# A change to a kernel

A Trainium2 kernel in raw Bass. Each change is traced through the code before it is run; then its result is given, and at the end why.

## The inputs

From the reference program:

~~~python
kernel_name = 'mk_gnn_preln_d2_gnn_r8_7c23f2'
~~~

The reference program's inputs, by name, type and shape:

~~~text
x: float32 [1250, 512]
src: int32 [20000]
dst: int32 [20000]
edge_attr_64: float32 [20000, 64]
L0_gnn_eps: float32 []
L0_gnn_W1: float32 [512, 1024]
L0_gnn_b1: float32 [1024]
L0_gnn_g1: float32 [1024]
L0_gnn_be1: float32 [1024]
L0_gnn_W2: float32 [1024, 512]
L0_gnn_b2: float32 [512]
L0_gnn_g2: float32 [512]
L0_gnn_be2: float32 [512]
L1_gnn_W1: float32 [1088, 512]
L1_gnn_b1: float32 [512]
L1_gnn_W2: float32 [512, 512]
L1_gnn_b2: float32 [512]
L1_gnn_W3: float32 [1024, 512]
L1_gnn_b3: float32 [512]
L1_gnn_W4: float32 [512, 512]
L1_gnn_b4: float32 [512]
L1_gnn_gamma: float32 [512]
L1_gnn_beta: float32 [512]
~~~

## The kernel

This version passes the check below. Parts that the changes do not touch are left out, as marked.

~~~python
from contextlib import ExitStack
import concourse.bass as bass
from concourse import mybir
ALU = mybir.AluOpType
ACT = mybir.ActivationFunctionType
F32 = mybir.dt.float32
F32R = mybir.dt.float32r
I32 = mybir.dt.int32
AX = mybir.AxisListType
P = 128
NODES, DIM, HID0, EDGE_DIM = 1250, 512, 1024, 64
EDGES = 20000
NT = -(-NODES // P)
NP = NT * P
KD = DIM // P
KH = HID0 // P
GROUP = 4
RING = 4
TILES = -(-EDGES // (GROUP * RING * P)) * GROUP * RING
GROUPS = TILES // GROUP
# ... lines 21 to 23 left out
PW = 2 * P
EDGE_PAIRS = -(-EDGES // PW)
LAST = (EDGE_PAIRS - 1) // 2
SLOTS = 4
# ... lines 28 to 35 stand in the diff
CB1, CG1, CBE1, CB2, CG2, CBE2, CB3 = 0, 8, 16, 24, 28, 32, 36
NCOLS = 40
ROW_B1, ROW_B2, ROW_B4, ROW_GAMMA, ROW_BETA = range(5)
def gnn_kernel(nc, x, src_cols, dst_cols, dst_rows, edge_attr_t, eps, cols, rows, w01, w02,
               w1, w2, w3, w4, out):
    ctx = ExitStack()
    with ctx:
        place = [nc.sbuf_base + (-nc.sbuf_base) % 64]
        def sb(name, shape, dt=F32, at=None):
            size = 4
            for n in shape[1:]:
                size *= n
            if at is None:
                at = place[0]
                place[0] += size + (-size) % 32
            return nc.alloc_sbuf_tensor_at(name, shape, dt, offset=at), at + size + (-size) % 32
        X, _ = sb("x_nodes", [P, NT, DIM])
        h_at = place[0]
        H, agg_at = sb("h_nodes", [P, NT, DIM])
        AGG, _ = sb("agg_nodes", [P, NT, DIM])
        t1_at = place[0]
        T1, _ = sb("act_t", [P, KD, NP])
        h1t_at = place[0]
        H1T, _ = sb("hidden_t", [P, KH, NP])
        wa_at = place[0]
        WA, wb_at = sb("weights_a", [P, 2 * KD, DIM])
        WB, w2_at = sb("weights_b", [P, 2 * KD, DIM])
        WA0 = WA[:, :, :].rearrange("p (k h) n -> p k (h n)", k=KD)
        UPAIRS = KD // 2
        W2_HI, _ = sb("w2_hi", [P, KD, DIM], F32R)
        W2_LO, _ = sb("w2_lo", [P, KD, DIM], F32R)
# ... lines 67 to 74 stand in the diff
        DST, _ = sb("dst", [P, TILES], I32)
        REL_G, _ = sb("dst_in_group", [P, TILES])
        REL_P, _ = sb("dst_in_pair", [P, TILES])
        FROM_LOW, _ = sb("from_low", [P, PAIRS + GROUPS])
# ... lines 79 to 86 stand in the diff
        MV, _ = sb("bn_mean_var", [P, KH, 2])
        LN_MV, _ = sb("ln_mean_var", [P, NT, 2])
        NBIAS, _ = sb("ln_bias", [P, NT])
        RSTD, _ = sb("rstd", [P, NT])
        TMP, _ = sb("tmp", [P, 5, NT])
        SCALE, _ = sb("bn_scale", [P, KH])
        SHIFT, _ = sb("bn_shift", [P, KH])
        EPS1, _ = sb("eps1", [P, 1])
        CONST, _ = sb("consts", [P, 2])
        PLACE, _ = sb("partition", [P, 1])
        iota_at = place[0]
        IOTA, _ = sb("iota", [P, NP])
        W4, at = sb("w4", [P, KD, DIM], at=iota_at)
        XWORK_0, at = sb("mish3_work_0", [P, 2, BW], at=at)
        XWORK_1, _ = sb("mish3_work_1", [P, 2, BW], at=b2_at)
        XWORK = (XWORK_0[:, :, :], XWORK_1[:, :, :])
        assert max(place[0], at) <= nc.sbuf_usable_end
        ROWS0, at = sb("gather_h", [P, RING, GROUP, DIM], at=t1_at)
        HOT0, at = sb("onehot_0", [P, RING, GROUP, P], at=at)
        DST_P, at = sb("dst_pairs", [PAIRS, 2 * P], I32, at=at)
        DST_G, at = sb("dst_groups", [GROUPS, GROUP * P], I32, at=at)
        RNG_P, at = sb("range_pairs", [PAIRS, R_WORDS], I32, at=at)
        RNG_G, at = sb("range_groups", [GROUPS, R_WORDS], I32, at=at)
        LOHI, at = sb("lowest_highest", [P, 2, 2], I32, at=at)
        MULTI, at = sb("past_window", [P, 2, 1], I32, at=at)
        RANGES_I, at = sb("ranges_int", [P, PAIRS + GROUPS, R_WORDS], I32, at=at)
        RANGES, at = sb("ranges", [P, PAIRS + GROUPS, R_WORDS], at=at)
        WINDOW, at = sb("in_window", [P, PAIRS + GROUPS], at=at)
        DSTF, at = sb("dst_f", [P, TILES], at=at)
        NEXT_P, at = sb("in_next_p", [P, TILES], at=at)
        NEXT_G, at = sb("in_next_g", [P, TILES], at=at)
        assert at <= h1t_at + 4 * KH * NP
        W2_RAW, WE_RAW = AGG[:, 0:KD, :], AGG[:, KD, :]
        W01_LO, _ = sb("w01_lo", [P, KD, HID0], F32R, at=wa_at)
        W01_HI, at = sb("w01_hi", [P, KD, HID0], F32R, at=w2_at)
        assert at <= w2_end
        W02_LO, _ = sb("w02_lo", [P, KH, DIM], F32R, at=wb_at)
        W02_HI, at = sb("w02_hi", [P, KH, DIM], F32R, at=agg_at)
        assert at <= t1_at
        Z0_HI, _ = sb("z0_t_hi", [P, KD, NP], F32R, at=t1_at)
        Z0_LO, _ = sb("z0_t_lo", [P, KD, NP], F32R, at=h_at)
        H1_LO, _ = sb("hidden_lo", [P, KH, NP], F32R, at=h1t_at)
        H1_HIGHS = [sb(f"hidden_hi_{n}", [P, KH // 2, NP], F32R, at=at)[0] for n, at in enumerate((h_at, w2_at))]
# ... lines 130 to 132 left out
        HT_HI, _ = sb("h_t_hi", [P, KD, NP], F32R, at=t1_at)
        HT_LO, _ = sb("h_t_lo", [P, KD, NP], F32R, at=h1t_at + 4 * KD * NP)
        W1_LO, _ = sb("w1_lo", [P, 2 * KD, DIM], F32R, at=wa_at)
        W1_HI, _ = sb("w1_hi", [P, 2 * KD, DIM], F32R, at=wb_at)
        PST, _ = sb("p_stage", [P, NT, DIM], at=h1t_at)
        EA, at = sb("mish1_work", [P, KD, PW], at=t1_at)
# ... lines 139 to 144 stand in the diff
        AT_R, at = sb("edge_attr_parts", [P, 2, PW], F32R, at=at)
# ... lines 146 to 151 stand in the diff
        AG_HI, _ = sb("agg_t_hi", [P, KD, NP], F32R, at=h1t_at + 4 * KD * NP)
        AG_LO, at = sb("agg_t_lo", [P, KD, NP], F32R, at=w2_at)
        assert at <= w2_end
        W3_HI, _ = sb("w3_hi", [P, 2 * KD, DIM], F32R, at=wa_at)
        W3_LO, _ = sb("w3_lo", [P, 2 * KD, DIM], F32R, at=wb_at)
        UT, _ = sb("u_t", [P, KD, NP], at=agg_at)
        BANKS = ctx.enter_context(nc.psum_tensor("banks", [P, 8, 512], F32))
        Z1, SEG, Z2 = BANKS[:, 0:2, :], BANKS[:, 2:4, :], BANKS[:, 4:8, :]
        TR = BANKS[:, 0:4, :]
        Z1v = Z1[:, :, :].rearrange("p b (c e) -> p (b c) e", c=2)
# ... lines 162 to 165 left out
        def sem(name):
            return ctx.enter_context(nc.semaphore(name))
        idx_in, small_in, w01_in, w02_in = (sem(n) for n in ("idx_in", "small_in", "w01_in", "w02_in"))
        x_in = [sem(f"x_in{g}") for g in range(LG)]
        split_in, w1_in, w3_in, w4_in = (sem(n) for n in ("split_in", "w1_in", "w3_in", "w4_in"))
        range_out, range_in, ranges_in, range_ready = (sem(n) for n in
            ("range_out", "range_in", "ranges_in", "range_ready"))
        pool_const, dve_const, dve_chain = (sem(n) for n in ("pool_const", "dve_const", "dve_chain"))
# ... lines 174 to 179 left out
        gat1 = [sem(f"gathered1_{j}") for j in range(SLOTS)]
        hot_ready, seg_done, agg_done = sem("hot_ready"), sem("seg_done"), sem("agg_done")
        xhot_ready, xseg_done, xagg_done = sem("xhot_ready"), sem("xseg_done"), sem("xagg_done")
        tr_done = sem("tr_done")
        w3_hi, w3_lo, ag_hi, ag_lo, hn_hi, hn_lo = (sem(n) for n in
            ("w3_hi_made", "w3_lo_made", "ag_hi_made", "ag_lo_made", "hn_hi_made", "hn_lo_made"))
        mm_done, mm_moved = sem("mm_done"), sem("mm_moved")
        bn_ready, bn_applied = sem("bn_ready"), sem("bn_applied")
        w01_hi, w01_lo, w02_hi, w02_lo, w1_hi, w1_lo = (sem(n) for n in
            ("w01_hi_made", "w01_lo_made", "w02_hi_made", "w02_lo_made", "w1_hi_made", "w1_lo_made"))
        z0_hi, z0_lo, h1_hi, h1_lo, ht_hi, ht_lo = (sem(n) for n in
            ("z0_hi_made", "z0_lo_made", "h1_hi_made", "h1_lo_made", "ht_hi_made", "ht_lo_made"))
# ... lines 192 to 202 stand in the diff
            ("y_done", "y_moved", "out_ready", "out_stored"))
# ... lines 204 to 209 stand in the diff
        VAR_LN2 = VAR_BN2 + KD
        VAR_LN3 = VAR_LN2 + LG
        SUMS0, SUMS1 = 1, GROUPS + 2
        XBANK = 4
        MM_1 = 0
        FREE = 4
# ... lines 216 to 280 left out
        def _(pool):
# ... lines 282 to 316 left out
            nc.gpsimd.tensor_copy(W02_HI[:, :, :], WB[:, :, :]).then_inc(w02_hi, 1)
            pool.wait_ge(w02_hi, 1)
            nc.gpsimd.tensor_tensor(W02_LO[:, :, :], WB[:, :, :], W02_HI[:, :, :].bitcast(F32), ALU.subtract).then_inc(w02_lo, 1)
            pool.wait_ge(w1_hi, 1)
            nc.gpsimd.tensor_tensor(W1_LO[:, :, :], WA[:, :, :], W1_HI[:, :, :].bitcast(F32), ALU.subtract).then_inc(w1_lo, 1)
            pool.wait_ge(agg_done, SUMS0 + GROUPS)
            def gather_p(i, j):
                s = SLOTS * i + j
# ... lines 325 to 331 stand in the diff
                pool.wait_ge(idx_copied, copied)
                for k in range(2):
                    nc.gpsimd.indirect_dma_start(
                        GP[:, 2 * j + k, :], None, p_tab[:, :],
                        bass.IndirectOffsetOnAxis(ap=IDX[:, j, k:k + 1], axis=0)).then_inc(gat1[j], 16)
            def gather_q(i, j):
                p_rows = reached(0, 64 * i + 32)
                pool.wait_ge(q_stored, TABLE_STORED)
                pool.wait_ge(gat1[j], p_rows)
                for k in range(2):
                    nc.gpsimd.indirect_dma_start(
                        GP[:, 2 * j + k, :], None, q_tab[:, :],
                        bass.IndirectOffsetOnAxis(ap=IDX[:, j, 2 + k:3 + k], axis=0),
                        compute_op=ALU.add).then_inc(gat1[j], 16)
            for j in range(SLOTS):
                gather_p(0, j)
            for j in range(SLOTS - 1):
                gather_q(0, j)
            def gathers(i, slots):
                for j in range(slots):
                    gather_p(i, j)
                    gather_q(i - (j == 0), (j - 1) % SLOTS)
            with pool.Fori(1, EDGE_PAIRS // SLOTS) as i:
# ... lines 355 to 360 stand in the diff
            pe.reg_mov(extras, 1)
            more = pe.alloc_register("pe_more")
            def load_extra(row):
                pe.load(more, range_words(row, R_EXTRA, 1))
                return pe.snap(more, min_val=0, max_val=NT - 1)
            def segment_sum(bank, hots, rows):
# ... lines 367 to 379 stand in the diff
                return [ROWS0[:, g, j, :] for j in range(GROUP)]
            def segment0(i, g):
                n = RING * i + g
                pe.wait_ge(gat0[g], 16 * GROUP * (i + 1))
                pe.wait_ge(hot_ready, n + 1)
                segment_sum(BANKS[:, g, :], [HOT0[:, g, j, :] for j in range(GROUP)], rows0(g)).then_inc(seg_done, 1)
            def groups0(i, last):
                for g in range(RING):
# ... lines 388 to 394 stand in the diff
            groups0(GROUPS // RING - 1, True)
            freed = []
            def transposes(source, ready, count, moved, base, back=False):
                for nt in range(NT):
                    n = len(freed)
                    pe.wait_ge(ready, count(nt))
                    if n >= 4:
                        pe.wait_ge(*freed[n - 4])
                    for c in range(KD):
                        view = source[:, c, nt * P:(nt + 1) * P] if back else source[:, nt, c * P:(c + 1) * P]
                        mm = pe.transpose(TR[:, n % 4, c * P:(c + 1) * P], view, IDENT[:, :])
                    mm.then_inc(tr_done, 1)
                    freed.append((moved, base + nt + 1))
            def product_t(base, weights, acts, kn, on, ready, count):
                def terms(k, o, b):
                    bank = Z2[:, bass.ds(b, 1), 0:BW].rearrange("p o n -> p (o n)")
                    nodes = bass.ds(b * BW, BW)
                    for n, (w, a) in enumerate(((0, 1), (1, 0), (0, 0))):
                        mm = pe.matmul(bank, weights[w][:, k, o * P:(o + 1) * P], acts[a](k)[:, nodes],
# ... lines 414 to 440 left out
            for part, moved, base in ((0, mm_moved, FREE + MM_PQ), (1, q_moved, 0)):
                for nt in range(NT):
# ... lines 443 to 445 left out
                    for k in range(KD):
                        for a, w in ((HT_LO, W1_HI), (HT_HI, W1_LO), (HT_HI, W1_HI)):
                            mm = pe.matmul(Z2[:, 2 * part + nt % 2, :], a[:, k, nt * P:(nt + 1) * P], w[:, KD * part + k, :],
                                           start=(k == 0 and a is HT_LO), stop=(k == KD - 1 and a is HT_HI and w is W1_HI))
# ... lines 450 to 520 stand in the diff
            transposes(H, h_ready, lambda nt: 2 * NT, hn_lo, 0)
            pe.wait_ge(w3_lo, KD)
            pe.wait_ge(ag_lo, NT)
            pe.wait_ge(hn_lo, NT)
            with pe.Fori(0, BLOCKS) as b:
                for o in range(KD):
                    pe.wait_ge(u_ready, UPAIRS * b + o // 2 + 1)
                    for k in range(2 * KD):
                        high, low = (HN_HI, HN_LO) if k < KD else (AG_HI, AG_LO)
                        for n, (w, a) in enumerate(((W3_HI, low), (W3_LO, high), (W3_HI, high))):
                            mm = pe.matmul(Z2[:, o, 0:BW], w[:, k, o * P:(o + 1) * P], a[:, k % KD, bass.ds(b * BW, BW)],
# ... lines 532 to 534 left out
            for nt in range(NT):
# ... lines 536 to 538 left out
                for k in range(KD):
                    mm = pe.matmul(SEG[:, nt % 2, :], UT[:, k, nt * P:(nt + 1) * P], W4[:, k, :],
# ... lines 541 to 543 left out
        def _(act):
# ... lines 545 to 598 left out
            nc.scalar.copy(W1_HI[:, :, :], WA[:, :, :]).then_inc(w1_hi, 1)
            normalise(H, X, ACT.Relu, VAR_LN2, h_ready)
            move_hi(HT_HI, 2 * NT, ht_hi)
            for nt in range(NT):
# ... lines 603 to 690 stand in the diff
                for q in range(UPAIRS):
                    n, work = UPAIRS * b + q, XWORK[q]
                    for o in (2 * q, 2 * q + 1):
                        act.wait_ge(mm_done, MM_PQ + 2 * NT + KD * b + o + 1)
                        nc.scalar.activation(UT[:, o, bass.ds(b * BW, BW)], Z2[:, o, 0:BW], ACT.Identity,
                                             bias=COLS[:, CB3 + o:CB3 + o + 1]).then_inc(u_bias, 1)
# ... lines 697 to 705 stand in the diff
        @block.vector
        def _(dve):
            chain = [0]
            def link(ins):
                chain[0] += 1
                ins.then_inc(dve_chain, 1)
                dve.wait_ge(dve_chain, chain[0])
# ... lines 713 to 752 left out
            def load_range(n, row):
                dve.load(range_regs[n], range_words(row, R_LOW, R_USED))
            def low_tile(n):
                return dve.snap(range_regs[n][R_LOW], min_val=0, max_val=NT - 1)
            def make_hots(hots, rel, tile, past=0):
                for j, at in enumerate(hots):
                    ins = nc.vector.tensor_scalar(at, IOTA[:, bass.ds(past * P, P)], rel[:, bass.ds(tile + j, 1)], None, ALU.is_equal)
                return ins
            def node_tile(nt):
                return AGG[:, bass.ds(nt, 1), :].rearrange("p o d -> p (o d)")
            def add_sums(n, row, bank):
                next_tile = dve.snap(range_regs[n][R_NEXT], min_val=0, max_val=NT - 1)
                for nt, where in ((low_tile(n), FROM_LOW), (next_tile, BELOW_LOW)):
# ... lines 766 to 772 stand in the diff
                    with dve.Fori(0, past) as k:
                        dve.reg_mov(past_low, low + k + 1)
                        nt = dve.snap(past_low, min_val=0, max_val=NT - 1)
                        n_extra = dve.snap(extras)
# ... lines 777 to 783 stand in the diff
            past_low = dve.alloc_register("dve_past_low")
# ... lines 785 to 795 stand in the diff
            nc.vector.memset(RNG_P[:, :], 0).then_inc(dve_chain, 1)
            link(nc.vector.memset(RNG_G[:, :], 0))
            dve.wait_ge(drow_in, 32)
            tables = [(rng, LOHI[0:n, t, :], MULTI[0:n, t, :]) for t, (rng, n) in enumerate(((RNG_P, PAIRS), (RNG_G, GROUPS)))]
            def for_tables(step):
                for n, (rng, lohi, multi) in enumerate(tables):
                    for ins in step(rng, lohi, multi):
                        ins.then_inc(dve_chain, 1)
                        chain[0] += 1
                dve.wait_ge(dve_chain, chain[0])
# ... lines 806 to 855 left out
            chain[0] += 2
            dve.wait_ge(dve_chain, chain[0])
            dve.wait_ge(small_in, 32)
            link(nc.vector.tensor_scalar(EPS1[:, :], EPS1[:, :], 1.0, None, ALU.add))
            dve.wait_ge(pool_const, 3)
            dve.wait_ge(range_in, 16)
            def hots0(n, g):
                load_range(g, PAIRS + n)
                make_hots([HOT0[:, g, j, :] for j in range(GROUP)], REL_G, GROUP * n).then_inc(hot_ready, 1)
# ... lines 865 to 871 stand in the diff
                add_sums(g, PAIRS + n, BANKS[:, g, :]).then_inc(agg_done, 1)
            for g in range(2):
                hots0(g, g)
            dve.wait_ge(h_ready, NT)
            nc.vector.tensor_scalar(AGG[:, :, :], H[:, :, :], EPS1[:, 0:1], None, ALU.mult).then_inc(agg_done, 1)
            link(nc.vector.tensor_tensor(X[:, :, :], X[:, :, :], H[:, :, :], ALU.add))
            with dve.Fori(0, GROUPS // RING - 1) as i:
# ... lines 879 to 915 left out
            dve.wait_ge(dve_chain, chain[0])
            def wide(row):
                return ROWS[:, row:row + 1, :].broadcast_to([P, NT, DIM])
            dve.wait_ge(h_ready, 2 * NT)
            link(nc.vector.tensor_tensor(X[:, :, :], X[:, :, :], wide(ROW_BETA), ALU.add))
            for nt in range(NT):
                dve.wait_ge(mm_done, MM_PQ + NT + nt + 1)
                nc.vector.tensor_tensor(AGG[:, nt, :], Z2[:, 2 + nt % 2, :], ROWS[:, ROW_B1, :], ALU.add).then_inc(q_moved, 1)
            def attr_rest(s, j):
# ... lines 925 to 1018 stand in the diff
            with dve.Fori(0, BLOCKS) as b:
                for q in range(UPAIRS):
                    n, work = UPAIRS * b + q, XWORK[q]
                    at = UT[:, 2 * q:2 * q + 2, bass.ds(b * BW, BW)]
                    dve.wait_ge(u_bias, 2 * n + 2)
                    dve.wait_ge(u_ready, UPAIRS + n - 1)
                    nc.vector.tensor_scalar(work, at, Z_MAX, None, ALU.min).then_inc(u_cut, 1)
                    dve.wait_ge(u_r, n + 1)
                    nc.vector.scalar_tensor_tensor(at, work, -0.5, at, ALU.add, ALU.mult).then_inc(u_ready, 1)
            def finish(g):
                a, b = LN_GROUPS[g]
                for nt in range(a, b):
                    dve.wait_ge(norm_done, nt + 1)
                    link(nc.vector.tensor_tensor(H[:, nt, :], H[:, nt, :], ROWS[:, ROW_GAMMA, :], ALU.mult))
                    nc.vector.tensor_tensor(H[:, nt, :], H[:, nt, :], X[:, nt, :], ALU.add).then_inc(out_ready, 1)
            for g, (a, b) in enumerate(LN_GROUPS):
                for nt in range(a, b):
                    dve.wait_ge(y_done, nt + 1)
                    nc.vector.scalar_tensor_tensor(H[:, nt, :], SEG[:, nt % 2, :], -2.0, H[:, nt, :], ALU.mult, ALU.add).then_inc(y_moved, 1)
# ... lines 1038 to 1059 left out
    rows = ["L1_gnn_b1", "L1_gnn_b2", "L1_gnn_b4", "L1_gnn_gamma", "L1_gnn_beta"]
# ... lines 1061 to 1082 left out
~~~

## The check

Each version is built for the chip and then run in the instruction-level simulator with its race detector on. The run must end, and the outputs must be finite and agree with the reference within bounds. A version can fail by a data race, a semaphore race, a deadlock, NaN or inf, wrong values, a read of memory that it has not written, or a refusal by the build. The simulator fills memory that was never written with NaN and refuses most reads of bytes that still belong to an earlier tile.

## Change 1, to the kernel above

~~~diff
--- before.py
+++ after.py
@@ -28,8 +28,9 @@
 BLOCKS = 4
 BW = NP // BLOCKS
 LN_EPS = BN_EPS = 1e-5
-E_MAX = 1e9
 Z_MAX = 20.0
+SQ_SCALE = 2.0 ** 33
+SQ_BACK = 2.0 ** -66
 BN_PIECES = [(b * BW, min((b + 1) * BW, NODES)) for b in range(BLOCKS)]
 LN_GROUPS = [(a, min(a + 3, NT)) for a in range(0, NT, 3)]
 LG = len(LN_GROUPS)
@@ -67,8 +68,8 @@
         WE_HI, _ = sb("we_hi", [P, DIM], F32R)
         WE_LO, w2_end = sb("we_lo", [P, DIM], F32R)
         b2_at = place[0]
-        B2_R, _ = sb("b2_parts", [64, DIM], F32R)
-        ONES_R, _ = sb("ones", [64, P], F32R)
+        B2_R, _ = sb("b2_parts", [P, DIM], F32R)
+        ONES_R, _ = sb("ones", [P, P], F32R)
         ROWS, _ = sb("rows", [P, 5, DIM])
         IDENT, _ = sb("ident", [P, P])
         SRC, _ = sb("src", [P, TILES], I32)
@@ -79,8 +80,10 @@
         BELOW_LOW, _ = sb("below_low", [P, PAIRS + GROUPS])
         RANGE, _ = sb("tile_range", [1, R_WORDS * (PAIRS + GROUPS)], I32)
         IDX, _ = sb("gather_index", [P, RING, 4], I32)
-        ONEHOT, _ = sb("onehot", [P, 2, P])
+        ONEHOT, _ = sb("onehot", [P, 2, 2, P], F32R)
+        xhot_at = place[0]
         XHOT, _ = sb("onehot_extra", [P, GROUP, P])
+        XHOT_R, _ = sb("onehot_extra_r", [P, 2, P], F32R, at=xhot_at)
         COLS, _ = sb("cols", [P, NCOLS])
         STATS, _ = sb("stats", [P, NT, 6])
         BSTATS, _ = sb("bn_stats", [P, KH, 6 * BLOCKS])
@@ -139,6 +142,7 @@
         EB, at = sb("mish2_work", [P, 2, DIM], at=at)
         HF, at = sb("h_full", [P, KD, PW], at=at)
         MSG, at = sb("message", [P, 2, DIM], at=at)
+        MSG_HI, at = sb("message_hi", [P, 2, DIM], F32R, at=at)
         assert at <= h1t_at
         GP, at = sb("gather_pq", [P, 2 * SLOTS, DIM], at=h1t_at)
         AT_RAW, at = sb("edge_attr", [P, 2, PW], at=at)
@@ -146,6 +150,7 @@
         assert at <= h1t_at + 4 * KD * NP
         H_HI, at = sb("h_hi", [P, 2, KD, PW], F32R, at=h1t_at + 4 * KD * NP)
         H_LO, at = sb("h_lo", [P, 2, KD, PW], F32R, at=at)
+        MSG_LO, at = sb("message_lo", [P, 2, DIM], F32R, at=at)
         assert at <= h1t_at + 4 * KH * NP
         HN_HI, _ = sb("hn_t_hi", [P, KD, NP], F32R, at=t1_at)
         HN_LO, _ = sb("hn_t_lo", [P, KD, NP], F32R, at=h1t_at)
@@ -192,11 +197,12 @@
         q_moved, p_stored, q_stored = sem("q_moved"), sem("p_stored"), sem("q_stored")
         attr_in = [sem(f"attr_in{j}") for j in range(2)]
         attr_hi, attr_ready = sem("attr_hi"), sem("attr_ready")
-        z1_done, a_exp, a_cut, a_sq, a_ln, a_r, h_full, h_hi, h_lo = ([sem(f"{n}_{h}") for h in range(2)] for n in
-            ("z1_done", "a_exp", "a_cut", "a_sq", "a_ln", "a_r", "h_full", "h_hi", "h_lo"))
+        z1_done, a_exp, a_sq, a_ln, a_r, h_hi, h_lo = (sem(n) for n in
+            ("z1_done", "a_exp", "a_sq", "a_ln", "a_r", "h_hi", "h_lo"))
+        h_full = [sem(f"h_full_{h}") for h in range(2)]
         z2_done = sem("z2_done")
-        b_exp, b_cut, b_sq, b_ln, b_r, msg_ready = (sem(n) for n in
-            ("b_exp", "b_cut", "b_sq", "b_ln", "b_r", "msg_ready"))
+        b_exp, b_sq, b_ln, b_r, msg_full, msg_hi, msg_lo = (sem(n) for n in
+            ("b_exp", "b_sq", "b_ln", "b_r", "msg_full", "msg_hi", "msg_lo"))
         u_bias, u_exp, u_cut, u_sq, u_ln, u_r, u_ready = (sem(n) for n in
             ("u_bias", "u_exp", "u_cut", "u_sq", "u_ln", "u_r", "u_ready"))
         y_done, y_moved, out_ready, out_stored = (sem(n) for n in
@@ -204,6 +210,10 @@
         block = ctx.enter_context(nc.Block())
         def range_words(row, word, n):
             return RANGE[0:1, bass.ds(R_WORDS * row + word, n)]
+        def live(s):
+            return not isinstance(s, int) or 0 <= s < EDGE_PAIRS
+        def after(s, first):
+            return not isinstance(s, int) or s >= first
         TR_R2 = NT
         VAR_BN1 = LG
         VAR_BN2 = VAR_BN1 + KH
@@ -325,7 +335,7 @@
                 in_psum, copied = reached(0, s - SLOTS + 1), reached(1, GROUPS + 2 * (s + 1))
                 pool.wait_ge(idx_in, 32)
                 if not isinstance(s, int) or s >= SLOTS:
-                    pool.wait_ge(z1_done[1], in_psum)
+                    pool.wait_ge(z1_done, in_psum)
                 nc.gpsimd.tensor_copy(IDX[:, j, 0:2], SRC[:, bass.ds(2 * s, 2)]).then_inc(idx_copied, 1)
                 nc.gpsimd.tensor_copy(IDX[:, j, 2:4], DST[:, bass.ds(2 * s, 2)]).then_inc(idx_copied, 1)
                 pool.wait_ge(p_stored, TABLE_STORED)
@@ -355,6 +365,12 @@
                 gathers(i, SLOTS)
             gathers(EDGE_PAIRS // SLOTS, EDGE_PAIRS % SLOTS)
             gather_q((EDGE_PAIRS - 1) // SLOTS, (EDGE_PAIRS - 1) % SLOTS)
+            for n in range(KD):
+                c = slice(2 * n, 2 * n + 2)
+                pool.wait_ge(w3_in, 16 * 2 * KD)
+                nc.gpsimd.tensor_copy(W3_HI[:, c, :], WB[:, c, :]).then_inc(w3_hi, 1)
+                pool.wait_ge(w3_hi, n + 1)
+                nc.gpsimd.tensor_tensor(W3_LO[:, c, :], WB[:, c, :], W3_HI[:, c, :].bitcast(F32), ALU.subtract).then_inc(w3_lo, 1)
         @block.tensor
         def _(pe):
             extras = pe.alloc_register("pe_extras")
@@ -367,13 +383,13 @@
                 for j, (hot, row) in enumerate(zip(hots, rows)):
                     mm = pe.matmul(bank, hot, row, start=(j == 0), stop=(j == len(hots) - 1))
                 return mm
-            def extra_tiles(more_tiles, bank, rows):
+            def extra_tiles(more_tiles, bank, hots, rows):
                 with pe.If(more_tiles > 0):
                     with pe.Fori(0, more_tiles) as _:
                         n = pe.snap(extras)
                         pe.wait_ge(xagg_done, n)
                         pe.wait_ge(xhot_ready, n + 1)
-                        segment_sum(bank, [XHOT[:, j, :] for j in range(len(rows))], rows).then_inc(xseg_done, 1)
+                        segment_sum(bank, hots, rows).then_inc(xseg_done, 1)
                         pe.reg_add(extras, extras, 1)
             pe.wait_ge(range_in, 16)
             def rows0(g):
@@ -388,7 +404,7 @@
                     more_tiles = load_extra(PAIRS + RING * i + g)
                     if not last or g < RING - 1:
                         segment0(i + (g + 1) // RING, (g + 1) % RING)
-                    extra_tiles(more_tiles, BANKS[:, XBANK, :], rows0(g))
+                    extra_tiles(more_tiles, BANKS[:, XBANK, :], [XHOT[:, j, :] for j in range(GROUP)], rows0(g))
             segment0(0, 0)
             with pe.Fori(0, GROUPS // RING - 1) as i:
                 groups0(i, False)
@@ -450,71 +466,65 @@
                     mm.then_inc(mm_done, 1)
             pe.wait_ge(mm_moved, FREE + MM_PQ + NT)
             pe.wait_ge(q_moved, NT)
-            def z1(i, j):
-                s = SLOTS * i + j
-                pe.wait_ge(gat1[j], 64 * (i + 1))
+            def z1(s, slot, j, gathered):
+                pe.wait_ge(gat1[slot], gathered)
                 for b in range(2):
-                    if not (isinstance(s, int) and s == 0):
+                    if after(s, 1):
                         pe.wait_ge(h_full[b], s)
                     for c in (2 * b, 2 * b + 1):
                         for k in range(2):
-                            pe.matmul(Z1v[:, c, k * P:(k + 1) * P], GP[:, 2 * j + k, c * P:(c + 1) * P],
+                            pe.matmul(Z1v[:, c, k * P:(k + 1) * P], GP[:, 2 * slot + k, c * P:(c + 1) * P],
                                       IDENT[:, :], is_transpose=True, skip_group_check=True,
                                       start=(c == 2 * b and k == 0), stop=False)
                     pe.wait_ge(attr_ready, s + 1)
                     for c in (2 * b, 2 * b + 1):
                         for w in (WE_HI, WE_LO):
-                            mm = pe.matmul(Z1v[:, c, :], w[:, c * P:(c + 1) * P], AT_R[:, j % 2, :],
+                            mm = pe.matmul(Z1v[:, c, :], w[:, c * P:(c + 1) * P], AT_R[:, j, :],
                                            skip_group_check=True, start=False, stop=(w is WE_LO and c == 2 * b + 1))
-                    mm.then_inc(z1_done[b], 1)
+                mm.then_inc(z1_done, 1)
             def z2(s, j, k):
+                at, e = Z2[:, 2 * j + k, :], slice(k * P, (k + 1) * P)
                 if k == 0:
-                    if not isinstance(s, int) or s >= 2:
-                        pe.wait_ge(msg_ready, 1 + s - 1)
-                    pe.wait_ge(h_lo[0], s + 1)
-                    pe.wait_ge(h_lo[1], s + 1)
-                at = Z2[:, 2 * j + k, :]
+                    if after(s, 2):
+                        pe.wait_ge(msg_full, s - 1)
+                    pe.wait_ge(h_hi, s + 1)
                 pe.matmul(at, ONES_R[:, :], B2_R[:, :], start=True, stop=False)
                 for c in range(KD):
-                    e = slice(k * P, (k + 1) * P)
-                    pe.matmul(at, H_LO[:, j, c, e], W2_HI[:, c, :], start=False, stop=False)
                     pe.matmul(at, H_HI[:, j, c, e], W2_LO[:, c, :], start=False, stop=False)
-                    mm = pe.matmul(at, H_HI[:, j, c, e], W2_HI[:, c, :], start=False, stop=(c == KD - 1))
+                    pe.matmul(at, H_HI[:, j, c, e], W2_HI[:, c, :], start=False, stop=False)
+                if k == 0:
+                    pe.wait_ge(h_lo, s + 1)
+                for c in range(KD):
+                    mm = pe.matmul(at, H_LO[:, j, c, e], W2_HI[:, c, :], start=False, stop=(c == KD - 1))
                 if k == 1:
                     mm.then_inc(z2_done, 1)
-            def segment1(s):
-                pe.wait_ge(msg_ready, 1 + s + 1)
-                segment_sum(SEG[:, 0, :], [ONEHOT[:, j, :] for j in range(2)], [MSG[:, j, :] for j in range(2)]).then_inc(seg_done, 1)
+            MSG_ROWS = [m[:, k, :] for k in range(2) for m in (MSG_HI, MSG_LO)]
+            def segment1(s, j):
+                pe.wait_ge(msg_lo, s + 1)
+                segment_sum(SEG[:, 0, :], [ONEHOT[:, j, k, :] for k in range(2) for _ in range(2)], MSG_ROWS).then_inc(seg_done, 1)
             def extras1(more_tiles):
-                extra_tiles(more_tiles, SEG[:, 1, :], [MSG[:, j, :] for j in range(2)])
-            def edge_step(i, j, first):
-                s = SLOTS * i + j
-                if not first:
-                    more_tiles = load_extra(s - 3)
-                z1(i, j)
-                z2(s - 1, (j - 1) % 2, 0)
-                if not first:
+                extra_tiles(more_tiles, SEG[:, 1, :], [XHOT_R[:, k, :] for k in range(2) for _ in range(2)], MSG_ROWS)
+            def edge_step(s, slot, gathered):
+                j = slot % 2
+                if live(s - 4):
+                    more_tiles = load_extra(s - 4)
+                if live(s):
+                    z1(s, slot, j, gathered)
+                if live(s - 2):
+                    z2(s - 2, j, 1)
+                if live(s - 4):
+                    segment1(s - 4, j)
+                if live(s - 1):
+                    z2(s - 1, 1 - j, 0)
+                if live(s - 4):
                     extras1(more_tiles)
-                z2(s - 1, (j - 1) % 2, 1)
-                segment1(s - 2)
-            z1(0, 0)
-            z1(0, 1)
-            for k in range(2):
-                z2(0, 0, k)
-            for j in range(2, SLOTS):
-                edge_step(0, j, j == 2)
+            for s in range(SLOTS):
+                edge_step(s, s, 64)
             with pe.Fori(1, EDGE_PAIRS // SLOTS) as i:
                 for j in range(SLOTS):
-                    edge_step(i, j, False)
-            for j in range(EDGE_PAIRS % SLOTS):
-                edge_step(EDGE_PAIRS // SLOTS, j, False)
-            more_tiles = load_extra(EDGE_PAIRS - 3)
-            extras1(more_tiles)
-            for k in range(2):
-                z2(EDGE_PAIRS - 1, (EDGE_PAIRS - 1) % 2, k)
-            for s in (EDGE_PAIRS - 2, EDGE_PAIRS - 1):
-                segment1(s)
-                extras1(load_extra(s))
+                    edge_step(SLOTS * i + j, j, 64 * (i + 1))
+            for s in range(EDGE_PAIRS - EDGE_PAIRS % SLOTS, EDGE_PAIRS + 4):
+                edge_step(s, s % SLOTS, 64 * (s // SLOTS + 1))
             extra_sums = pe.snap(extras)
             pe.wait_ge(xagg_done, extra_sums)
             transposes(AGG, agg_done, lambda nt: SUMS1 + EDGE_PAIRS, ag_lo, 0)
@@ -603,88 +613,64 @@
                 act.wait_ge(mm_done, MM_PQ + nt + 1)
                 nc.scalar.copy(PST[:, nt, :], Z2[:, nt % 2, :]).then_inc(mm_moved, 1)
             nc.scalar.preload_act_table_set("natural_log_exp_and_others")
-            def exp1(s, h):
-                act.wait_ge(z1_done[h], s + 1)
-                if not (isinstance(s, int) and s == 0):
-                    act.wait_ge(h_full[h], s)
-                nc.scalar.activation(EA[:, 2 * h:2 * h + 2, :], Z1v[:, 2 * h:2 * h + 2, :], ACT.Exp).then_inc(a_exp[h], 1)
-            def log1(s, h):
-                act.wait_ge(a_sq[h], s + 1)
-                nc.scalar.activation(EA[:, 2 * h:2 * h + 2, :], EA[:, 2 * h:2 * h + 2, :], ACT.Ln, bias=CONST[:, 0:1]).then_inc(a_ln[h], 1)
-            def inv1(s, h):
-                act.wait_ge(a_ln[h], s + 1)
-                nc.scalar.activation(EA[:, 2 * h:2 * h + 2, :], EA[:, 2 * h:2 * h + 2, :], ACT.Exp, scale=-1.0).then_inc(a_r[h], 1)
-            def hi1(s, j, h):
-                act.wait_ge(h_full[h], s + 1)
-                if not isinstance(s, int) or s >= 2:
-                    act.wait_ge(z2_done, s - 1)
-                nc.scalar.copy(H_HI[:, j, 2 * h:2 * h + 2, :], HF[:, 2 * h:2 * h + 2, :]).then_inc(h_hi[h], 1)
+            def exp1(s):
+                act.wait_ge(z1_done, s + 1)
+                if after(s, 1):
+                    act.wait_ge(h_full[1], s)
+                nc.scalar.activation(EA[:, :, :], Z1v[:, :, :], ACT.Exp).then_inc(a_exp, 1)
+            def sq1(s):
+                act.wait_ge(a_exp, s + 1)
+                nc.scalar.activation(EA[:, :, :], EA[:, :, :], ACT.Square, bias=SQ_SCALE, scale=SQ_SCALE).then_inc(a_sq, 1)
+            def log1(s):
+                act.wait_ge(a_sq, s + 1)
+                nc.scalar.activation(EA[:, :, :], EA[:, :, :], ACT.Ln, bias=1.0, scale=SQ_BACK).then_inc(a_ln, 1)
+            def inv1(s):
+                act.wait_ge(a_ln, s + 1)
+                nc.scalar.activation(EA[:, :, :], EA[:, :, :], ACT.Exp, scale=-1.0).then_inc(a_r, 1)
             def exp2(s, j):
                 act.wait_ge(z2_done, s + 1)
-                act.wait_ge(msg_ready, 1 + s)
+                if after(s, 1):
+                    act.wait_ge(msg_full, s)
                 nc.scalar.activation(EB[:, :, :], Z2[:, 2 * j:2 * j + 2, :], ACT.Exp).then_inc(b_exp, 1)
             def sq2(s):
-                act.wait_ge(b_cut, s + 1)
-                nc.scalar.activation(EB[:, :, :], EB[:, :, :], ACT.Square).then_inc(b_sq, 1)
+                act.wait_ge(b_exp, s + 1)
+                nc.scalar.activation(EB[:, :, :], EB[:, :, :], ACT.Square, bias=SQ_SCALE, scale=SQ_SCALE).then_inc(b_sq, 1)
             def log2(s):
                 act.wait_ge(b_sq, s + 1)
-                nc.scalar.activation(EB[:, :, :], EB[:, :, :], ACT.Ln, bias=CONST[:, 0:1]).then_inc(b_ln, 1)
+                nc.scalar.activation(EB[:, :, :], EB[:, :, :], ACT.Ln, bias=1.0, scale=SQ_BACK).then_inc(b_ln, 1)
             def inv2(s):
                 act.wait_ge(b_ln, s + 1)
                 nc.scalar.activation(EB[:, :, :], EB[:, :, :], ACT.Exp, scale=-1.0).then_inc(b_r, 1)
-            def attr_high(i, j):
-                s = 2 * i + j
-                act.wait_ge(attr_in[j], 16 * (i + 1))
-                if not isinstance(s, int) or s >= 2:
-                    act.wait_ge(z1_done[1], s - 1)
+            def attr_high(s, j, loaded):
+                act.wait_ge(attr_in[j], loaded)
+                if after(s, 2):
+                    act.wait_ge(z1_done, s - 1)
                 nc.scalar.copy(AT_R[:, j, :], AT_RAW[:, j, :]).then_inc(attr_hi, 1)
-            def mish_a(s, j):
-                for h in range(2):
-                    exp1(s, h)
-                for h in range(2):
-                    log1(s, h)
-                for h in range(2):
-                    inv1(s, h)
-                for h in range(2):
-                    hi1(s, j, h)
-            def mish_b(s, j):
-                exp2(s, j)
-                sq2(s)
-                log2(s)
-                inv2(s)
-            def edge_step(i, j, more):
-                s = 2 * i + j
-                exp2(s - 2, j)
-                exp1(s, 0)
-                sq2(s - 2)
-                exp1(s, 1)
-                log2(s - 2)
-                inv2(s - 2)
-                for step in (log1, inv1):
-                    for h in range(2):
-                        step(s, h)
-                if more:
-                    attr_high(i + j, 1 - j)
-                for h in range(2):
-                    hi1(s, j, h)
+            def edge_step(s, j, loaded):
+                if live(s):
+                    exp1(s)
+                    sq1(s)
+                    log1(s)
+                if live(s - 2):
+                    exp2(s - 2, j)
+                if live(s):
+                    inv1(s)
+                if live(s - 2):
+                    sq2(s - 2)
+                    log2(s - 2)
+                if live(s + 2):
+                    attr_high(s + 2, j, loaded)
+                if live(s - 2):
+                    inv2(s - 2)
             for j in range(2):
-                attr_high(0, j)
-            mish_a(0, 0)
-            attr_high(1, 0)
-            mish_a(1, 1)
-            with act.Fori(1, LAST) as i:
+                attr_high(j, j, 16)
+            for s in range(2):
+                edge_step(s, s, 32)
+            with act.Fori(1, LAST - 1) as i:
                 for j in range(2):
-                    edge_step(i, j, True)
-            def w3_high(n):
-                nc.scalar.copy(W3_HI[:, 2 * n:2 * n + 2, :], WB[:, 2 * n:2 * n + 2, :]).then_inc(w3_hi, 1)
-            act.wait_ge(w3_in, 16 * 2 * KD)
-            w3_high(0)
-            for s in range(2 * LAST, EDGE_PAIRS):
-                edge_step(LAST, s % 2, s < EDGE_PAIRS - 1)
-            w3_high(1)
-            for n, s in enumerate((EDGE_PAIRS - 2, EDGE_PAIRS - 1)):
-                mish_b(s, s % 2)
-                w3_high(2 + n)
+                    edge_step(2 * i + j, j, 16 * (i + 2))
+            for s in range(2 * (LAST - 1), EDGE_PAIRS + 2):
+                edge_step(s, s % 2, 16 * (s // 2 + 2))
             move_hi(AG_HI, 3 * NT, ag_hi, scale=-2.0)
             move_hi(HN_HI, 4 * NT, hn_hi)
             with act.Fori(0, BLOCKS) as b:
@@ -697,9 +683,9 @@
                     act.wait_ge(u_cut, n + 1)
                     nc.scalar.activation(work, work, ACT.Exp).then_inc(u_exp, 1)
                     act.wait_ge(u_exp, n + 1)
-                    nc.scalar.activation(work, work, ACT.Square, bias=CONST[:, 0:1]).then_inc(u_sq, 1)
+                    nc.scalar.activation(work, work, ACT.Square, bias=1.0).then_inc(u_sq, 1)
                     act.wait_ge(u_sq, n + 1)
-                    nc.scalar.activation(work, work, ACT.Ln, bias=CONST[:, 0:1]).then_inc(u_ln, 1)
+                    nc.scalar.activation(work, work, ACT.Ln, bias=1.0).then_inc(u_ln, 1)
                     act.wait_ge(u_ln, n + 1)
                     nc.scalar.activation(work, work, ACT.Exp, scale=-1.0).then_inc(u_r, 1)
             normalise(H, H, ACT.Identity, VAR_LN3, norm_done)
@@ -766,7 +752,7 @@
                     at = node_tile(nt)
                     ins = nc.vector.scalar_tensor_tensor(at, bank, where[:, bass.ds(row, 1)], at, ALU.mult, ALU.add)
                 return ins
-            def sums_extra(n, rel, tile, tiles, bank, added):
+            def sums_extra(n, rel, tile, hots, bank, added):
                 past = dve.snap(range_regs[n][R_EXTRA], min_val=0, max_val=NT - 1)
                 with dve.If(past > 0):
                     low = low_tile(n)
@@ -777,7 +763,7 @@
                         dve.wait_ge(agg_done, added)
                         dve.wait_ge(xseg_done, n_extra)
                         dve.wait_ge(xagg_done, n_extra)
-                        make_hots([XHOT[:, j, :] for j in range(tiles)], rel, tile, k + 1).then_inc(xhot_ready, 1)
+                        make_hots(hots, rel, tile, k + 1).then_inc(xhot_ready, 1)
                         dve.wait_ge(xseg_done, n_extra + 1)
                         nc.vector.tensor_tensor(node_tile(nt), node_tile(nt), bank, ALU.add).then_inc(xagg_done, 1)
                         dve.reg_add(extras, extras, 1)
@@ -785,11 +771,10 @@
             def wait_extras():
                 extra = dve.snap(extras)
                 dve.wait_ge(xagg_done, extra)
-            nc.vector.memset(CONST[:, 0:1], 1.0).then_inc(dve_chain, 1)
             nc.vector.memset(B2_R[:, :].bitcast(F32), 0.0).then_inc(dve_chain, 1)
             nc.vector.memset(ONES_R[:, :].bitcast(F32), 1.0).then_inc(dve_chain, 1)
-            chain[0] += 4
-            for n, (start, count) in enumerate(((mm_moved, FREE), (u_ready, UPAIRS), (msg_ready, 1),
+            chain[0] += 3
+            for n, (start, count) in enumerate(((mm_moved, FREE), (u_ready, UPAIRS),
                                                 (xhot_ready, 1), (xseg_done, 1), (xagg_done, 1))):
                 nc.vector.memset(TMP[:, 0, n:n + 1], 0.0).then_inc(start, count)
             nc.vector.memset(CONST[:, 1:2], LN_EPS).then_inc(dve_const, 1)
@@ -865,7 +850,7 @@
             def group0(n, g, ahead):
                 if ahead:
                     hots0(n + 2, (g + 2) % RING)
-                sums_extra(g, REL_G, GROUP * n, GROUP, BANKS[:, XBANK, :], SUMS0 + n)
+                sums_extra(g, REL_G, GROUP * n, [XHOT[:, j, :] for j in range(GROUP)], BANKS[:, XBANK, :], SUMS0 + n)
                 wait_extras()
                 dve.wait_ge(seg_done, n + 1)
                 dve.wait_ge(agg_done, SUMS0 + n)
@@ -925,94 +910,77 @@
                 dve.wait_ge(attr_hi, s + 1)
                 low = AT_R[EDGE_DIM:P, j, :]
                 nc.vector.tensor_tensor(low, AT_RAW[EDGE_DIM:P, j, :], low.bitcast(F32), ALU.subtract).then_inc(attr_ready, 1)
-            def cut1(s, h):
-                dve.wait_ge(a_exp[h], s + 1)
-                at = EA[:, 2 * h:2 * h + 2, :]
-                nc.vector.tensor_scalar(at, at, E_MAX, 1.0, ALU.min, ALU.add).then_inc(a_cut[h], 1)
-            def sq1(s, h):
-                dve.wait_ge(a_cut[h], s + 1)
-                at = EA[:, 2 * h:2 * h + 2, :]
-                nc.vector.tensor_tensor(at, at, at, ALU.mult).then_inc(a_sq[h], 1)
             def full1(s, h):
-                dve.wait_ge(a_r[h], s + 1)
-                if not (isinstance(s, int) and s == 0):
-                    dve.wait_ge(h_lo[h], s)
+                dve.wait_ge(a_r, s + 1)
+                if after(s, 1):
+                    dve.wait_ge(h_lo, s)
                 nc.vector.scalar_tensor_tensor(HF[:, 2 * h:2 * h + 2, :].rearrange("p c e -> p (c e)"),
                                                EA[:, 2 * h:2 * h + 2, :].rearrange("p c e -> p (c e)"),
                                                -0.5, Z1[:, h, :], ALU.add, ALU.mult).then_inc(h_full[h], 1)
-            def lo1(s, j, h):
-                dve.wait_ge(h_hi[h], s + 1)
-                c = slice(2 * h, 2 * h + 2)
-                nc.vector.tensor_tensor(H_LO[:, j, c, :], HF[:, c, :], H_HI[:, j, c, :].bitcast(F32), ALU.subtract).then_inc(h_lo[h], 1)
-            def cut2(s):
-                dve.wait_ge(b_exp, s + 1)
-                nc.vector.tensor_scalar(EB[:, :, :], EB[:, :, :], E_MAX, 1.0, ALU.min, ALU.add).then_inc(b_cut, 1)
-            def hots1(s):
-                make_hots([ONEHOT[:, k, :] for k in range(2)], REL_P, 2 * s).then_inc(hot_ready, 1)
+            def hi1(s, j):
+                for h in range(2):
+                    dve.wait_ge(h_full[h], s + 1)
+                if after(s, 2):
+                    dve.wait_ge(z2_done, s - 1)
+                nc.vector.tensor_copy(H_HI[:, j, :, :], HF[:, :, :]).then_inc(h_hi, 1)
+            def lo1(s, j):
+                dve.wait_ge(h_hi, s + 1)
+                nc.vector.tensor_tensor(H_LO[:, j, :, :], HF[:, :, :], H_HI[:, j, :, :].bitcast(F32), ALU.subtract).then_inc(h_lo, 1)
+            def hots1(s, j):
+                make_hots([ONEHOT[:, j, k, :] for k in range(2)], REL_P, 2 * s).then_inc(hot_ready, 1)
             def message(s, j):
                 dve.wait_ge(b_r, s + 1)
+                if after(s, 1):
+                    dve.wait_ge(msg_lo, s)
                 nc.vector.scalar_tensor_tensor(MSG[:, :, :].rearrange("p k d -> p (k d)"), EB[:, :, :].rearrange("p k d -> p (k d)"),
                                                -0.5, Z2[:, 2 * j:2 * j + 2, :].rearrange("p k d -> p (k d)"),
-                                               ALU.add, ALU.mult).then_inc(msg_ready, 1)
+                                               ALU.add, ALU.mult).then_inc(msg_full, 1)
+            def hi2(s):
+                dve.wait_ge(msg_full, s + 1)
+                dve.wait_ge(seg_done, GROUPS + s)
+                nc.vector.tensor_copy(MSG_HI[:, :, :], MSG[:, :, :]).then_inc(msg_hi, 1)
+            def lo2(s):
+                dve.wait_ge(msg_hi, s + 1)
+                nc.vector.tensor_tensor(MSG_LO[:, :, :], MSG[:, :, :], MSG_HI[:, :, :].bitcast(F32), ALU.subtract).then_inc(msg_lo, 1)
             def sums1(s, n):
                 wait_extras()
                 dve.wait_ge(seg_done, GROUPS + s + 1)
                 dve.wait_ge(agg_done, SUMS1 + s)
                 add_sums(n, s, SEG[:, 0, :]).then_inc(agg_done, 1)
-                sums_extra(n, REL_P, 2 * s, 2, SEG[:, 1, :], SUMS1 + s + 1)
-            def mish_a(s, j):
-                for step in (cut1, sq1, full1):
+                sums_extra(n, REL_P, 2 * s, [XHOT_R[:, k, :] for k in range(2)], SEG[:, 1, :], SUMS1 + s + 1)
+            def edge_step(s, j):
+                if live(s - 2):
+                    load_range(j, s - 2)
+                if live(s):
                     for h in range(2):
-                        step(s, h)
-                for h in range(2):
-                    lo1(s, j, h)
-            def mish_b(s, j):
-                load_range(j, s)
-                cut2(s)
-                sums1(s - 1, 1 - j)
-                hots1(s)
-                message(s, j)
-            def edge_step(s, j, first, more):
-                load_range(j, s - 2)
-                cut2(s - 2)
-                if not first:
+                        full1(s, h)
+                    hi1(s, j)
+                if live(s - 3):
+                    lo2(s - 3)
+                if live(s - 2):
+                    message(s - 2, j)
+                if live(s + 2):
+                    attr_rest(s + 2, j)
+                if live(s - 2):
+                    hots1(s - 2, j)
+                if live(s):
+                    lo1(s, j)
+                if live(s - 3):
                     sums1(s - 3, 1 - j)
-                hots1(s - 2)
-                for h in range(2):
-                    cut1(s, h)
-                    sq1(s, h)
-                message(s - 2, j)
-                for h in range(2):
-                    full1(s, h)
-                if more:
-                    attr_rest(s + 1, 1 - j)
-                for h in range(2):
-                    lo1(s, j, h)
+                if live(s - 2):
+                    hi2(s - 2)
             for j in range(2):
                 attr_rest(j, j)
             dve.wait_ge(q_stored, TABLE_STORED)
             nc.vector.memset(AGG[:, :, :], 0.0).then_inc(agg_done, 1)
-            mish_a(0, 0)
-            attr_rest(2, 0)
-            mish_a(1, 1)
-            for j in range(2):
-                edge_step(2 + j, j, j == 0, True)
-            with dve.Fori(2, LAST) as i:
+            for s in range(4):
+                edge_step(s, s % 2)
+            with dve.Fori(2, LAST - 1) as i:
                 for j in range(2):
-                    edge_step(2 * i + j, j, False, True)
-            def w3_low(n):
-                dve.wait_ge(w3_hi, n + 1)
-                c = slice(2 * n, 2 * n + 2)
-                nc.vector.tensor_tensor(W3_LO[:, c, :], WB[:, c, :], W3_HI[:, c, :].bitcast(F32), ALU.subtract).then_inc(w3_lo, 1)
-            for s in range(2 * LAST, EDGE_PAIRS):
-                edge_step(s, s % 2, False, s < EDGE_PAIRS - 1)
-            for n, s in enumerate((EDGE_PAIRS - 2, EDGE_PAIRS - 1)):
-                mish_b(s, s % 2)
-                w3_low(n)
-            w3_low(2)
-            sums1(EDGE_PAIRS - 1, (EDGE_PAIRS - 1) % 2)
+                    edge_step(2 * i + j, j)
+            for s in range(2 * (LAST - 1), EDGE_PAIRS + 3):
+                edge_step(s, s % 2)
             dve.wait_ge(agg_done, SUMS1 + EDGE_PAIRS)
-            w3_low(3)
             move_lo(AG_LO, AG_HI, 3 * NT, ag_hi, ag_lo, scale=-2.0)
             move_lo(HN_LO, HN_HI, 4 * NT, hn_hi, hn_lo)
             link(nc.vector.tensor_tensor(H[:, :, :], H[:, :, :], wide(ROW_B4), ALU.add))
~~~

### Trace

1. The diff in order.
 - `E_MAX` goes; `SQ_SCALE = 2**33` and `SQ_BACK = 2**-66` come.
 - `B2_R` and `ONES_R` grow to 128 partitions. `ONEHOT` becomes `[P,2,2,P]` F32R, and `XHOT_R` aliases `XHOT`.
 - `MSG_HI` and `MSG_LO` are new.
 - Per-half semaphores collapse, except `h_full`. `msg_ready` becomes `msg_full`, `msg_hi`, `msg_lo`.
 - The W3 split moves to Pool.
 - PE, ACT and DVE edge pipelines are rewritten around `live`/`after`.
 - The 1.0 constant in `CONST[:, 0:1]` becomes an immediate, and `chain[0]` gets 3.

2. Overlay space. NT=10, NP=1280. At `t1_at`: EA 4096 + EB 4096 + HF 4096 + MSG 4096 + MSG_HI 4096 = 20480, and T1 is 4·1280·4 = 20480. The assert holds with equality. The second overlay is H_HI 8192 + H_LO 8192 + MSG_LO 4096 = 20480, starting 20480 into H1T's 40960: equality again.

3. Main space. Only ONEHOT adds, 1024 bytes. Summing up to W2/WE gives 176128, then B2/ONES 2560, ROWS 10240, IDENT 512, four index arrays 2560. With PAIRS=80, FROM_LOW and BELOW_LOW take 960. IDX 64, ONEHOT and XHOT 4096, and the small tables 1856 bring it to 198976. W4 and XWORK_0 add 10752, giving 209728 plus RANGE at 480·R_WORDS. R_WORDS and PAIRS are in omitted lines, and no line gives the number of the base. With R_WORDS=4 it is 211648 against about 212,800. The total cannot be formed exactly; a small risk remains. XWORK_1 still takes exactly B2_R plus ONES_R, 2560.

4. Initial writes. The DVE memsets on `dve_chain` are B2_R, ONES_R, RNG_P: 3, and `link(RNG_G)` makes 4. `chain[0] += 3` matches. The memsets span all 128 rows, so the added rows of B2_R are zero and those of ONES_R multiply zero. Printed readers of `CONST[:, 0:1]` are all replaced.

5. ACT arithmetic. Square yields 2^66·(1+e)²; Ln takes 2^-66 of it plus 1, so Exp(-ln) gives 1/(1+(1+e)²), as before. Square overflows only for 1+e above 2^31, z near 21.5. Ordinary activations stay far below. The Trainium skill's ScalarE page allows immediate scale and bias, so `bias=SQ_SCALE` is a legal operand.

6. Pool's W3. Does writing W3_HI over WA meet PE's W1_LO reads? Pool has waited `q_stored`, which follows the Q moves and hence those matmuls. WB is covered by `w3_in` at 128. The slices 0:2, 2:4, 4:6, 6:8 cover all eight chunks, `w3_hi` reaches 4 and `w3_lo` 4 = KD for PE. Each W3_LO waits for its W3_HI copy before overwriting WB in place.

7. Trip counts. EDGE_PAIRS=79, LAST=39. PE: s=0..3, loop 4..75, tail 76..82; z1 to 78, z2 k=1 of 78 at 80, segment1 of 78 at 82. ACT: 0..1, loop 2..75, tail 76..80. DVE: 0..3, loop 4..75, tail 76..81. Gather count at s=76 is 64·20, four gathers of 16 per trip. `attr_high(s+2)` uses 16·(s//2+2), which at s=2 is 48, the third load of slot 0. All match.

8. Middle trip s=10 for deadlock. PE z1(10) needs h_full 10 from full1(9) and attr_ready 11 from DVE step 8. z2(8,k=1) follows and gives z2_done 9. ACT does exp1/sq1/log1(10), exp2(8), inv1(10). DVE does full1(10), hi1(10), lo2(7), message(8), lo1(10), then sums1(7), which waits for segment1(7). PE step 10 meanwhile does segment1(6), z2(9,k=0) with msg_full 8 and h_lo 10, both earlier, then extras1(6), answered in DVE step 9. PE step 11 does z1(11), z2(9,k=1), segment1(7): msg_lo 8 exists. If extras are needed, PE first does z2(10,k=0), needing msg_full 9 and h_lo 11, both already issued by DVE step 10. No cycle.

9. Buffer reuse.
 - HF: full1(s) waits h_lo ≥ s.
 - EA: z1_done implies PE saw h_full[0], and exp1 waits h_full[1].
 - H_HI slot: hi1(s) waits z2_done s-1, covering z2(s-2).
 - Z2 pair: z2(t) waits msg_full t-1, covering message(t-2), which followed exp2(t-2).
 - MSG: message(t) waits msg_lo t.

10. Against PE's reads of MSG_HI hi2(t) waits only seg_done GROUPS+t; could extras1(t-1) still read MSG_HI? At DVE step s, sums1(s-3) including its `xseg_done` wait precedes hi2(s-2). That closes it, and MSG_LO follows hi2.

11. ONEHOT. hots1(s-2) overwrites the slot of s-4; sums1(s-4) in step s-1 had waited for that segment. PE reads it after msg_lo of t, issued after hots1(t); the Trainium skill's TensorE page calls DVE strict FIFO. The same order protects SEG bank 2: add_sums(t-1) precedes lo2(t). The hot list k0,k0,k1,k1 matches MSG_ROWS.

12. Zero waits. ACT's loop begins at s=2, so exp2(0) waits `msg_full` ≥ 0 from a register. The old code offset `msg_ready` by one, so its least wait was 1. Semantically the wait is met at once, and EB has no earlier reader to protect. No printed line makes a zero wait illegal, though it stays an unresolved oddity.

13. Range registers: load_range(j, s-2) precedes sums1 of that row, one step later, with `1-j`; the right register is read. PE's row s-4 matches segment1(s-4) and DVE's sum of that row.

14. Epilogue aliases. AG_HI lies over MSG_LO and HN_HI over MSG_HI; both are written after transposes that PE issues after its last segment and extras, and after agg_done SUMS1+79. AG_LO over W2 comes later than all z2.

15. Forecast: no race or cycle is expected. The remaining risks are the narrow SBUF total, the zero-valued wait and large activations. The riskiest new access is hi2's write of MSG_HI against PE's extras, closed by `dve.wait_ge(xseg_done, n_extra + 1)` inside the preceding sums1. A pass is the likely result.

Verdict before the run: it passes the check (chance of passing: 72 in 100).

### Result

The version passed the check. It also gave the right result on a Trainium2 chip.

## Why change 1 passed

A near version deadlocked:

~~~text
DeadlockException: Deadlock detected!
simulate(): machine quiescent with 5 timeline(s) still parked — deadlock:
  The program has branches, so an instruction said to be still to come may never run.
  Core 0: ACT is stuck at I-4224 (EventSemaphore, just before kernel.py:647): attr_in1 (Sem170) is 624 and must be >= 640. Everything found on this core that adds to it has run; SP I-294 (DMACopy, kernel.py:273) is the last in program order.
[cut]
~~~

From that version to this one (the hunks that bear on the fault; 4 others are left out):

~~~diff
--- before.py
+++ after.py
@@ -666,8 +667,8 @@
             for s in range(2):
                 edge_step(s, s, 32)
-            with act.Fori(1, LAST) as i:
+            with act.Fori(1, LAST - 1) as i:
                 for j in range(2):
                     edge_step(2 * i + j, j, 16 * (i + 2))
-            for s in range(2 * LAST, EDGE_PAIRS + 2):
+            for s in range(2 * (LAST - 1), EDGE_PAIRS + 2):
                 edge_step(s, s % 2, 16 * (s // 2 + 2))
             move_hi(AG_HI, 3 * NT, ag_hi, scale=-2.0)
@@ -977,8 +976,8 @@
             for s in range(4):
                 edge_step(s, s % 2)
-            with dve.Fori(2, LAST) as i:
+            with dve.Fori(2, LAST - 1) as i:
                 for j in range(2):
                     edge_step(2 * i + j, j)
-            for s in range(2 * LAST, EDGE_PAIRS + 3):
+            for s in range(2 * (LAST - 1), EDGE_PAIRS + 3):
                 edge_step(s, s % 2)
             dve.wait_ge(agg_done, SUMS1 + EDGE_PAIRS)
~~~

The easiest place to break it is the loop end. `live(s)` returns True for anything that is not an int, so inside a `Fori` it guards nothing. EDGE_PAIRS is 79 and LAST is 39.

With the near version's `act.Fori(1, LAST)`, i reaches 38 and s reaches 77. `attr_high(s + 2, j, loaded)` then asks for pair 79, which does not exist, and waits on `attr_in[1]` for 16·(38+2) = 640. Odd pairs 1 to 77 are 39 loads, or 624. That is the message: "attr_in1 (Sem170) is 624 and must be >= 640", with everything that adds to it already run.

Here `act.Fori(1, LAST - 1)` ends at i = 37, s = 75, so the last loop request is pair 77 at 16·39 = 624. The tail from 76 uses Python ints. Pair 78 waits on `attr_in[0]` for 640, which 40 even loads give, and `live(79)` drops the next.

`dve.Fori(2, LAST - 1)` does the same for `attr_rest`. Its old bound alone would have waited for `attr_hi` 80, against 79 copies in this version (not run).

The deciding rule comes from the code: a Python guard such as `live` is always true on a register value, so with that guard alone the loop bound must keep s + 2 below 79. The message confirms the count.

The trace in hindsight. Step 7 decided it in part. Its loop ranges and the 16·(s//2+2) formula are right, but it tested `attr_high` only at s=2. It never took the last loop trip, s=75, nor said that `live` is always true on a register.



Step 3 rested on the left-out R_WORDS and PAIRS, and on the SBUF base, whose number no line gives. Step 5 guessed that activations stay small. Step 6 leaned on unprinted `w3_in` loads. The pass shows that the space fits, that the register-valued `msg_full` ≥ 0 wait of step 12 is accepted, and that these inputs stay within bounds. It does not show what happens above z near 21.5. No second fault was named.

To carry over. When a software pipeline guards its look-ahead with a Python test that is always true on a loop register, compute the furthest look-ahead of the last in-loop trip on each engine. Compare its wait with the total the producers can ever add.
